# A change to a kernel

A Trainium2 kernel in Tile for eight cores. Each change is traced through the code before it is run; then its result is given, and at the end why.

## The inputs

From the reference program:

~~~python
kernel_name = 'mk_adaln_ffn_d1_seqx_r4_30d875'
~~~

The reference program's inputs, by name, type and shape, before any split over the cores:

~~~text
x: bfloat16 [2, 1024, 256]
cond_1024: bfloat16 [2, 256]
L0_cond_weight: bfloat16 [256, 256]
L0_ffn_router_w: bfloat16 [8, 256]
L0_ffn_router_b: bfloat16 [8]
L0_ffn_lang_w: bfloat16 [4, 256]
L0_ffn_lang_b: bfloat16 [4]
L0_ffn_w1: bfloat16 [8, 256, 1024]
L0_ffn_b1: bfloat16 [8, 1024]
L0_ffn_w2: bfloat16 [8, 1024, 256]
L0_ffn_b2: bfloat16 [8, 256]
~~~

## The kernel

This version passes the check below.

~~~python
from concourse import bass, mybir
from concourse.replica_groups import get_cc_xor_peer_info
P = 128
E = 8
J = 6
C = 16 * J
JG = 2
NG = J // JG
CG = 16 * JG
T = 2
D = 256
KD = 2
H = 1024
M = 8
NL = 4
J0 = 4
PARTS = ((1, 4), (4, 8))
PB = (128, 64)
LATE = range(J0 // JG, T * P // CG)
NGA = LATE[-1] + 1
F32 = mybir.dt.float32
BF = mybir.dt.bfloat16
ALU = mybir.AluOpType
ACTF = mybir.ActivationFunctionType
AX = mybir.AxisListType
ET = mybir.EngineType
ALL = ("core_a", "core_b", "hbm")
def input_shard_spec():
    return {
        "x": (None, ALL, None),
        "L0_ffn_w1": (ALL, None, None),
        "L0_ffn_b1": (ALL, None),
        "L0_ffn_w2": (ALL, None, None),
        "L0_ffn_b2": (ALL, None),
    }
def kernel(tc, ins, outs):
    nc = tc.nc
    out = outs[0]
    x = ins["x"]
    cond = ins["cond_1024"]
    W = ins["L0_cond_weight"]
    rw, rb = ins["L0_ffn_router_w"], ins["L0_ffn_router_b"]
    lw, lb = ins["L0_ffn_lang_w"], ins["L0_ffn_lang_b"]
    w1, b1, w2, b2 = ins["L0_ffn_w1"], ins["L0_ffn_b1"], ins["L0_ffn_w2"], ins["L0_ffn_b2"]
    G = [list(range(8))]
    V, A, PE, PL = nc.vector, nc.scalar, nc.tensor, nc.gpsimd
    with tc.sbuf_pool(name="sb", bufs=1) as sb, tc.psum_pool(name="ps", bufs=1) as ps:
        def st(shape, dt, name):
            return sb.tile(shape, dt, name=name)
        def pa(shape, dt):
            return ps.tile(shape, dt, name="pa", tag="pa", bufs=2)
        def pb(shape, dt):
            return ps.tile(shape, dt, name="pb", tag="pb", bufs=5)
        rx = [st([P, E, KD, CG], BF, f"rx{g}") for g in range(NG)]
        rxl = {g: st([P, E, KD, CG], BF, f"rxl{g}") for g in LATE}
        ry = [st([P, JG, D], BF, f"ry{g}") for g in range(NG)]
        ryl = {g: st([P, JG, D], BF, f"ryl{g}") for g in LATE}
        evl = [st([P, E, D], BF, f"evl{t}") for t in range(T)]
        fla = st([2 * E, E, 1], BF, "fla")
        ev = [st([P, E, D], BF, f"ev{t}") for t in range(T)]
        shared = [t[:] for t in rx + ry + ev + [fla]]
        shared_late = [t[:] for t in [*rxl.values()] + [*ryl.values()] + evl]
        engines = {ET.PE, ET.DVE, ET.Activation, ET.SP, ET.Pool}
        with tc.manual_schedule(engines=engines):
          with tc.collective(replica_groups=G, shared_outs=shared, sems=8) as cc:
            sx0, sx12, sy01, sy2, so0, *so1 = cc.sems
            Wn = st([P, KD, D], BF, "Wn")
            nc.sync.dma_start(out=Wn[:], in_=W.rearrange("(k p) o -> p k o", p=P))
            cn = st([T, D], BF, "cn")
            nc.scalar.dma_start(out=cn[:], in_=cond[:, :])
            Rn = st([12, D], BF, "Rn")
            nc.sync.dma_start(out=Rn[4:12, :], in_=rw[:, :])
            xn = st([P, T, D], BF, "xn")
            nc.sync.dma_start(out=xn[:], in_=x.rearrange("b p d -> p b d"))
            nc.sync.dma_start(out=Rn[0:4, :], in_=lw[:, :])
            eps = st([P, 1], F32, "eps")
            V.memset(eps[:], 1e-8)
            warm = st([P, 1], F32, "warm")
            A.activation(out=warm[:], in_=eps[:], func=ACTF.Sqrt)
            ones = st([P, P], BF, "ones")
            V.memset(ones[:], 1.0)
            nines = st([2, P], BF, "nines")
            V.memset(nines[:], 9.0)
            lp = st([P, T, NL + 1], F32, "lp")
            V.memset(lp[:], 0.0)
            ident = st([P, P], BF, "ident")
            V.memset(ident[:], 0.0)
            PL.affine_select(out=ident[:], in_=ident[:], compare_op=ALU.not_equal, fill=1.0, base=0, pattern=[[-1, P]], channel_multiplier=1)
            brow = st([2, 12], BF, "brow")
            V.memset(brow[:], 0.0)
            tie = st([2, E], F32, "tie")
            PL.iota(tie[:], pattern=[[1, E]], base=0, channel_multiplier=0, allow_small_or_imprecise_dtypes=True)
            V.tensor_scalar(out=brow[:, 4:12], in0=tie[:], scalar1=-(2.0 ** -20), scalar2=None, op0=ALU.mult)
            nc.sync.dma_start(out=brow[0:1, 0:4], in_=lb.rearrange("(o n) -> o n", o=1))
            nc.sync.dma_start(out=brow[0:1, 4:12], in_=rb.rearrange("(o n) -> o n", o=1))
            tri = st([P, P], BF, "tri")
            PL.affine_select(out=tri[:], in_=ones[:], compare_op=ALU.is_ge, fill=0.0, base=0, pattern=[[1, P]], channel_multiplier=-1)
            iot = st([P, T * P], BF, "iot")
            PL.iota(iot[:], pattern=[[1, T * P]], base=1, channel_multiplier=0, allow_small_or_imprecise_dtypes=True)
            crow = st([1, E, 16], BF, "crow")
            PL.iota(crow[:], pattern=[[0, E], [1, 16]], base=1, channel_multiplier=0, allow_small_or_imprecise_dtypes=True)
            jrow = st([P, JG * NGA], F32, "jrow")
            PL.iota(jrow[:], pattern=[[16, JG * NGA]], base=0, channel_multiplier=0, allow_small_or_imprecise_dtypes=True)
            lim = st([2 * E, T], F32, "lim")
            V.memset(lim[:, 0:1], 16.0 * J0)
            V.memset(lim[:, 1:2], 16.0 * J)
            sel = st([2 * E, 2, E, 16], BF, "sel")
            V.memset(sel[:], 0.0)
            for q in range(2):
                PL.affine_select(out=sel[:, q], in_=sel[:, q], compare_op=ALU.not_equal, fill=1.0, base=-E * q, pattern=[[-1, E], [0, 16]], channel_multiplier=1)
            w1s = st([P, KD, H], BF, "w1s")
            nc.sync.dma_start(out=w1s[:], in_=w1[0].rearrange("(k p) h -> p k h", p=P))
            b1n = st([M, P], BF, "b1n")
            nc.sync.dma_start(out=b1n[:], in_=b1[0].rearrange("(m p) -> m p", p=P))
            w2s = st([P, M, D], BF, "w2s")
            nc.sync.dma_start(out=w2s[:], in_=w2[0].rearrange("(m p) d -> p m d", p=P))
            b2s = st([P, D], BF, "b2s")
            nc.sync.dma_start(out=b2s[:], in_=b2.broadcast_to([P, D]))
            fill_ps = ps.tile([P, P], F32, name="fill", tag="fill", bufs=1)
            def filler(n):
                for _ in range(n):
                    PE.matmul(fill_ps[:], lhsT=ones[:], rhs=ones[:], start=True, stop=True)
            filler(18)
            pc = pa([P, KD, T], BF)
            for k in range(KD):
                PE.transpose(pc[:, k, :], cn[:, k * P:(k + 1) * P], ident[0:T, 0:T])
            csq = st([P, KD, T], BF, "csq")
            A.activation(out=csq[:], in_=pc[:], func=ACTF.Square, scale=1.0 / 16)
            W2q = st([P, KD, D], BF, "W2q")
            V.tensor_tensor(out=W2q[:], in0=Wn[:], in1=Wn[:], op=ALU.mult)
            ys = st([P, KD, T], F32, "ys")
            V.tensor_scalar(out=ys[:], in0=pc[:], scalar1=1.0 / 16, scalar2=None, op0=ALU.mult)
            pWT = [pb([P, D], BF) for k in range(KD)]
            def wt(oc, ic):
                PE.transpose(pWT[oc][:, ic * P:(ic + 1) * P], Wn[:, ic, oc * P:(oc + 1) * P], ident[:])
            wt(0, 0)
            wt(0, 1)
            pd = pb([P, KD, T], F32)
            for oc in range(KD):
                for ic in range(KD):
                    PE.matmul(pd[:, oc, :], lhsT=W2q[:, ic, oc * P:(oc + 1) * P], rhs=csq[:, ic, :], start=ic == 0, stop=ic == KD - 1)
            wt(1, 0)
            wt(1, 1)
            sq = st([P, KD, T], F32, "sq")
            A.activation(out=sq[:], in_=pd[:], func=ACTF.Sqrt, bias=eps[:, 0:1])
            WT = st([P, KD, D], BF, "WT")
            A.copy(out=WT[:, 1], in_=pWT[1][:])
            Wy = st([P, KD, T, D], BF, "Wy")
            def scaled(eng, k, t):
                eng.tensor_scalar(out=Wy[:, k, t, :], in0=Wn[:, k, :], scalar1=ys[:, k, t:t + 1], scalar2=None, op0=ALU.mult)
            scaled(PL, 0, 0)
            scaled(PL, 1, 0)
            scaled(PL, 0, 1)
            ysB = st([P, KD, T, 12], F32, "ysB")
            V.tensor_copy(out=ysB[:, :, :, 0:4], in_=ys[:].unsqueeze(3).broadcast_to([P, KD, T, 4]))
            V.tensor_scalar(out=ysB[:, :, :, 4:12], in0=ys[:].unsqueeze(3).broadcast_to([P, KD, T, 8]), scalar1=10.0, scalar2=None, op0=ALU.mult)
            V.tensor_copy(out=WT[:, 0], in_=pWT[0][:])
            dcol = st([P, KD, T], F32, "dcol")
            V.reciprocal(out=dcol[:], in_=sq[:])
            pRT = pa([P, KD, 12], BF)
            for k in range(KD):
                PE.transpose(pRT[:, k, :], Rn[:, k * P:(k + 1) * P], ident[0:12, 0:12])
            pxT = pb([P, KD, T, P], BF)
            for t in range(T):
                for k in range(KD):
                    PE.transpose(pxT[:, k, t, :], xn[:, t, k * P:(k + 1) * P], ident[:])
            xT = st([P, KD, T, P], BF, "xT")
            A.copy(out=xT[:], in_=pxT[:])
            A.activation(out=warm[:], in_=xT[:, 0, 0, 0:1], func=ACTF.Exp, scale=0.0)
            filler(3)
            RTb = pRT[:].unsqueeze(2).broadcast_to([P, KD, T, 12])
            dcb = dcol[:].unsqueeze(3).broadcast_to([P, KD, T, 12])
            dRh = st([P, KD, T, 12], BF, "dRh")
            V.tensor_tensor(out=dRh[:], in0=RTb, in1=dcb, op=ALU.mult)
            dRf = st([P, KD, T, 12], F32, "dRf")
            V.tensor_tensor(out=dRf[:], in0=RTb, in1=dcb, op=ALU.mult)
            scaled(V, 1, 1)
            dRl = st([P, KD, T, 12], BF, "dRl")
            V.tensor_tensor(out=dRl[:], in0=dRf[:], in1=dRh[:], op=ALU.subtract)
            dg = st([P, KD, T, P], BF, "dg")
            def diag(t):
                V.tensor_tensor(out=dg[:, :, t], in0=ident[:].unsqueeze(1).broadcast_to([P, KD, P]), in1=dcol[:, :, t:t + 1].broadcast_to([P, KD, P]), op=ALU.mult)
            diag(0)
            pM = pa([P, KD, T, 12], F32)
            for ic in range(KD):
                n = 0
                for part in (dRh, dRl):
                    for oc in range(KD):
                        PE.matmul(pM[:, ic], lhsT=WT[:, oc, ic * P:(ic + 1) * P], rhs=part[:, oc], start=n == 0, stop=n == 3)
                        n += 1
                    if ic == 0 and part is dRh:
                        filler(3)
            Mh = st([P, KD, T, 12], BF, "Mh")
            V.tensor_tensor(out=Mh[:], in0=pM[:], in1=ysB[:], op=ALU.mult)
            Mf = st([P, KD, T, 12], F32, "Mf")
            V.tensor_tensor(out=Mf[:], in0=pM[:], in1=ysB[:], op=ALU.mult)
            Ml = st([P, KD, T, 12], BF, "Ml")
            V.tensor_tensor(out=Ml[:], in0=Mf[:], in1=Mh[:], op=ALU.subtract)
            diag(1)
            pL = pa([P, T, 12], F32)
            PE.matmul(pL[:], lhsT=ones[0:2, :], rhs=brow[:].unsqueeze(1).broadcast_to([2, T, 12]), start=True, stop=False)
            PE.matmul(pL[:, :, 4:12], lhsT=nines[:], rhs=brow[:, 4:12].unsqueeze(1).broadcast_to([2, T, E]), start=False, stop=False)
            filler(1)
            pdr = [pb([P, D], F32) for t in range(T)]
            ph = [pb([P, D], F32) for t in range(T)]
            def d_matmul(t):
                for k in range(KD):
                    PE.matmul(pdr[t][:, k * P:(k + 1) * P], lhsT=ones[:], rhs=dg[:, k, t, :], start=True, stop=True)
            def h0_matmul(t):
                for k in range(KD):
                    PE.matmul(ph[t][:], lhsT=xT[:, k, t, :], rhs=Wy[:, k, t, :], start=k == 0, stop=k == 1)
            def logits(part):
                for t in range(T):
                    for k in range(KD):
                        PE.matmul(pL[:, t, :], lhsT=xT[:, k, t, :], rhs=part[:, k, t, :], start=False, stop=part is Ml and t == 1 and k == 1)
            drow = st([P, T, D], F32, "drow")
            d_matmul(0)
            A.copy(out=drow[:, 0, :], in_=pdr[0][:])
            filler(1)
            logits(Mh)
            filler(2)
            logits(Ml)
            h0_matmul(0)
            filler(8)
            d_matmul(1)
            pmisc = pa([P, 16], F32)
            PE.matmul(pmisc[:, 0:1], lhsT=crow[:].rearrange("p e c -> p (e c)"), rhs=ones[0:1, 0:1], start=True, stop=True)
            PE.matmul(pmisc[:, 8:16], lhsT=b1n[:], rhs=ident[0:M, 0:M], start=True, stop=True)
            h0_matmul(1)
            filler(3)
            h0 = st([P, T, D], BF, "h0")
            def h0_evac(t):
                V.tensor_tensor(out=h0[:, t, :], in0=ph[t][:], in1=drow[:, t, :], op=ALU.mult)
            nmx = st([P, T], F32, "nmx")
            V.tensor_reduce(out=nmx[:], in_=pL[:, :, 0:4], axis=AX.X, op=ALU.max, negate=True)
            for t in range(T):
                A.activation(out=lp[:, t, 0:4], in_=pL[:, t, 0:4], func=ACTF.Exp, bias=nmx[:, t:t + 1])
            A.copy(out=drow[:, 1, :], in_=pdr[1][:])
            misc = st([P, 16], F32, "misc")
            A.copy(out=misc[:, 0:1], in_=pmisc[:, 0:1])
            A.copy(out=misc[:, 8:16], in_=pmisc[:, 8:16])
            cst = st([P, JG * NGA], F32, "cst")
            PL.tensor_scalar(out=cst[:], in0=jrow[:], scalar1=misc[:, 0:1], scalar2=None, op0=ALU.add)
            h0_evac(0)
            A.activation(out=warm[:], in_=lp[:, 1, 0:1], func=ACTF.Gelu)
            ew = st([P, T, 4], F32, "ew")
            V.tensor_tensor(out=ew[:], in0=lp[:, :, 0:4], in1=lp[:, :, 1:5], op=ALU.add)
            sl = st([P, T], F32, "sl")
            V.tensor_reduce(out=sl[:], in_=lp[:, :, 0:4], axis=AX.X, op=ALU.add)
            rl = st([P, T, E], F32, "rl")
            for t in range(T):
                V.scalar_tensor_tensor(
                    out=rl[:, t, :].rearrange("p (a i) -> p a i", a=2),
                    in0=pL[:, t, 4:12].rearrange("p (a i) -> p a i", a=2), scalar=sl[:, t:t + 1],
                    in1=ew[:, t, :].unsqueeze(1).broadcast_to([P, 2, 4]), op0=ALU.mult, op1=ALU.add)
            mx = st([P, T, 8], F32, "mx")
            for t in range(T):
                V.max(out=mx[:, t, :], in_=rl[:, t, :])
            mask = st([P, T, E], BF, "mask")
            V.tensor_tensor(out=mask[:], in0=rl[:], in1=mx[:, :, 1:2].broadcast_to([P, T, E]), op=ALU.is_ge)
            rs = st([P, T], F32, "rs")
            V.reciprocal(out=rs[:], in_=sl[:])
            h0_evac(1)
            z = st([P, T], F32, "z")
            PL.tensor_tensor(out=z[:].unsqueeze(2), in0=mx[:, :, 0:1], in1=mx[:, :, 1:2], op=ALU.subtract)
            PL.tensor_tensor(out=z[:], in0=z[:], in1=rs[:], op=ALU.mult)
            th = st([P, T], F32, "th")
            A.activation(out=th[:], in_=z[:], func=ACTF.Tanh, scale=0.05)
            hm = st([P, T, E], F32, "hm")
            PL.tensor_scalar(out=hm[:], in0=mask[:], scalar1=0.5, scalar2=None, op0=ALU.mult)
            filler(2)
            pp = pa([P, T, E], F32)
            PE.matmul(pp[:, 0, :], lhsT=tri[:], rhs=mask[:, 0, :], start=True, stop=True)
            PE.matmul(pp[:, 1, :], lhsT=ones[:], rhs=mask[:, 0, :], start=True, stop=False)
            PE.matmul(pp[:, 1, :], lhsT=tri[:], rhs=mask[:, 1, :], start=False, stop=True)
            pos = st([P, T, E, 2], BF, "pos")
            V.tensor_tensor(out=pos[:], in0=pp[:].unsqueeze(3).broadcast_to([P, T, E, 2]), in1=mask[:].unsqueeze(3).broadcast_to([P, T, E, 2]), op=ALU.mult)
            filler(6)
            Dm = [st([P, T, E, CG], BF, f"Dm{g}") for g in range(NG)]
            def tiles(g):
                return range(T) if g * JG < J0 else range(1, T)
            def one_hot(g):
                for t in tiles(g):
                    V.tensor_tensor(
                        out=Dm[g][:, t].rearrange("p e (c r) -> p e c r", r=2),
                        in0=iot[:, g * CG:(g + 1) * CG].rearrange("p (c r) -> p c r", r=2).unsqueeze(1).broadcast_to([P, E, CG // 2, 2]),
                        in1=pos[:, t].unsqueeze(2).broadcast_to([P, E, CG // 2, 2]), op=ALU.is_equal)
            snd = [st([P, E, KD, CG], BF, f"snd{g}") for g in range(NG)]
            pD = {}
            def dispatch(g):
                for k in range(KD):
                    pD[g, k] = pb([P, E, CG], F32)
                for t in tiles(g):
                    for k in range(KD):
                        PE.matmul(pD[g, k][:], lhsT=h0[:, t, k * P:(k + 1) * P], rhs=Dm[g][:, t], start=t == tiles(g)[0], stop=t == 1)
            def send_x(g):
                V.tensor_copy(out=snd[g][:, :, 0, :], in_=pD[g, 0][:])
                A.copy(out=snd[g][:, :, 1, :], in_=pD[g, 1][:])
                n = cc.remote_dma_broadcast_einops(rx[g][:], snd[g][:], remote_sem=sx12 if g else sx0, rearrange="R P S k c -> S P R k c")
                if g == 0:
                    cc.wait_inc(sx0, n, acquire=[rx[0][:]])
                elif g == NG - 1:
                    cc.wait_inc(sx12, n * (NG - 1), acquire=[r[:] for r in rx[1:]])
            gm = st([P, T, E], F32, "gm")
            pg = st([P, T, 2 * E], BF, "pg")
            one_hot(0)
            V.tensor_tensor(out=gm[:], in0=rl[:], in1=mx[:, :, 0:1].broadcast_to([P, T, E]), op=ALU.is_ge)
            PL.tensor_tensor(out=gm[:], in0=gm[:], in1=hm[:], op=ALU.subtract)
            PL.tensor_tensor(out=gm[:], in0=gm[:], in1=th[:].unsqueeze(2).broadcast_to([P, T, E]), op=ALU.mult)
            PL.tensor_tensor(out=pg[:, :, E:2 * E], in0=gm[:], in1=hm[:], op=ALU.add)
            A.copy(out=pg[:, :, 0:E], in_=pos[:, :, :, 0])
            dispatch(0)
            one_hot(1)
            dispatch(1)
            send_x(0)
            ppg = pa([2 * E, T, P], BF)
            for t in range(T):
                PE.transpose(ppg[:, t, :], pg[:, t, :], ident[:])
            one_hot(2)
            dispatch(2)
            send_x(1)
            pgT = st([2 * E, T, P], BF, "pgT")
            posB = st([P, T, P], BF, "posB")
            gateB = st([P, T, P], BF, "gateB")
            St = st([P, J, T, P], BF, "St")
            A.copy(out=pgT[:], in_=ppg[:])
            send_x(2)
            filler(4)
            ppb = [pa([P, T, P], F32) for q in range(2)]
            for q in range(2):
                PE.matmul(ppb[q][:], lhsT=sel[:, q].rearrange("p e c -> p (e c)"), rhs=pgT[:], start=True, stop=True)
            V.tensor_copy(out=posB[:], in_=ppb[0][:])
            V.tensor_copy(out=gateB[:], in_=ppb[1][:])
            top = st([2 * E, T], F32, "top")
            over = st([2 * E, T], F32, "over")
            flag = st([2 * E, 1], BF, "flag")
            anyf = st([2 * E, 1], BF, "anyf")
            flagi = st([1, 1], mybir.dt.int32, "flagi")
            def send_flag():
                V.tensor_reduce(out=top[:], in_=pgT[:], axis=AX.X, op=ALU.max)
                V.tensor_tensor(out=over[:], in0=top[:], in1=lim[:], op=ALU.is_gt)
                V.tensor_tensor(out=flag[:], in0=over[:, 0:1], in1=over[:, 1:2], op=ALU.max)
                cc.remote_dma_broadcast_einops(fla[:], flag[:], remote_sem=sy01, repeat="R p f -> S p R f")
            def sum_flags():
                V.tensor_reduce(out=anyf[:], in_=fla[:, :, 0], axis=AX.X, op=ALU.max)
                pf = pa([1, 1], F32)
                PE.matmul(pf[:], lhsT=anyf[:], rhs=ones[0:2 * E, 0:1], start=True, stop=True)
                V.tensor_copy(out=flagi[:], in_=pf[:])
            def smat(j):
                t0 = 0 if j < J0 else 1
                V.scalar_tensor_tensor(out=St[:, j, t0:], in0=posB[:, t0:], scalar=cst[:, j:j + 1], in1=gateB[:, t0:], op0=ALU.is_equal, op1=ALU.mult)
            h1 = [st([P, M, JG, E, 16], BF, f"h1{g}") for g in range(NG)]
            y = [st([P, JG, D], BF, f"y{g}") for g in range(NG)]
            def mm1(g, m):
                p1 = pb([P, E, CG], F32)
                for k in range(KD):
                    PE.matmul(p1[:], lhsT=w1s[:, k, m * P:(m + 1) * P], rhs=rx[g][:, :, k, :], start=k == 0, stop=k == 1)
                A.activation(out=h1[g][:, m].rearrange("p j s c -> p s j c"), in_=p1[:].rearrange("p s (j c) -> p s j c", c=16), func=ACTF.Gelu, bias=misc[:, 8 + m:9 + m])
            def mm2_part(g, j, p2, m0, m1):
                p2 = pb([P, D], F32) if p2 is None else p2
                for m in range(m0, m1):
                    PE.matmul(p2[:], lhsT=h1[g][:, m, j], rhs=w2s[:, m, :], start=m == 0, stop=m == M - 1)
                if m1 == M:
                    V.tensor_tensor(out=y[g][:, j, :], in0=p2[:], in1=b2s[:], op=ALU.add)
                return p2
            def mm2(g, j):
                mm2_part(g, j, None, 0, M)
            def send_y(g):
                n = cc.remote_dma_broadcast_einops(ry[g][:], y[g][:], remote_sem=sy01 if g < NG - 1 else sy2, rearrange="R (S c) j d -> S (R c) j d")
                if g == NG - 2:
                    cc.wait_inc(sy01, n * NG, acquire=[fla[:]] + [r[:] for r in ry[:NG - 1]])
                elif g == NG - 1:
                    cc.wait_inc(sy2, n, acquire=[ry[g][:]])
            osb = [st([P, D], BF, f"osb{t}") for t in range(T)]
            tiles_last = (J0 // JG - 1, NG - 1)
            def combine(po, t, g, c0, c1):
                for j in range(JG):
                    PE.matmul(po[:], lhsT=St[:, g * JG + j, t, :], rhs=ry[g][:, j, c0:c1], start=t == 0 and g == j == 0, stop=g == tiles_last[t] and j == JG - 1)
            def store(eng, t, p0, p1, a, b):
                eng.dma_start(out=out[t, a * P:b * P, :].rearrange("(r p) d -> p r d", p=P)[p0:p1], in_=ev[t][p0:p1, a:b, :])
            def send_o(t):
                n = PB[t]
                for arm in tc.SwitchCoreId([ET.Pool, ET.SP, ET.Activation], n=512):
                    rank = arm.logical % E
                    peers = [get_cc_xor_peer_info(arm.logical - rank + r, r, node_id_4=arm.node_id_4) for r in range(1, E)]
                    if rank:
                        to = peers[rank - 1]
                        q = [q for q, (a, b) in enumerate(PARTS) if a <= rank < b][0]
                        cc.remote_dma(ev[t][0:n, rank, :], osb[t][0:n, :], remote_sem=so1[q] if t else so0, pid=to.peer_pid, routing_id=to.peer_routing_id, dma_engine_mask=to.peer_dma_mask)
                    if n < P and rank:
                        cc.remote_dma_broadcast_einops(ev[t][n:, :, :], osb[t][n:, :], remote_sem=so1[-1], repeat="R P d -> S P R d")
                    if rank == 0:
                        nc.sync.dma_start(out=out[t, 0:P, :], in_=osb[t][:])
                        for q, (a, b) in enumerate(PARTS if t else ((1, E),)):
                            cc.wait_inc(so1[q] if t else so0, sum(p.peer_dma_mask.bit_count() for p in peers[a - 1:b - 1]), acquire=[ev[t][0:n, a:b, :]])
                            store(nc.scalar if t and q else nc.sync, t, 0, n, a, b)
                    if n < P:
                        cc.wait_inc(so1[-1], 2 * (E - 1), acquire=[ev[t][n:, 1:, :]])
                        if rank == 0:
                            store(nc.sync, t, n, P, 1, E)
            for m in range(8):
                mm1(0, m)
            for m in range(3):
                mm1(1, m)
            mm2(0, 0)
            smat(0)
            smat(1)
            send_flag()
            for m in range(3, 6):
                mm1(1, m)
            mm2(0, 1)
            send_y(0)
            smat(2)
            smat(3)
            for m in range(6, 8):
                mm1(1, m)
            mm1(2, 0)
            mm1(2, 1)
            mm2(1, 0)
            mm2(1, 1)
            send_y(1)
            smat(4)
            smat(5)
            for m in range(2, 8):
                mm1(2, m)
            p2 = mm2_part(2, 0, None, 0, 2)
            po = pa([P, D], F32)
            combine(po, 0, 0, 0, D)
            combine(po, 0, 1, 0, D)
            V.tensor_tensor(out=osb[0][:], in0=po[:], in1=xn[:, 0, :], op=ALU.add)
            send_o(0)
            mm2_part(2, 0, p2, 2, M)
            mm2(2, 1)
            send_y(2)
            sum_flags()
            half = [pb([P, P], F32) for c in range(2)]
            for c in range(2):
                PE.matmul(half[c][:], lhsT=ident[:], rhs=xn[:, 1, c * P:(c + 1) * P], start=True, stop=False)
                for g in range(NG - 1):
                    combine(half[c], 1, g, c * P, (c + 1) * P)
            for c in range(2):
                combine(half[c], 1, NG - 1, c * P, (c + 1) * P)
            V.tensor_copy(out=osb[1][:, 0:P], in_=half[0][:])
            A.copy(out=osb[1][:, P:], in_=half[1][:])
            send_o(1)
          late = nc.values_load(flagi[0:1, 0:1], engines=[*engines], min_val=0, max_val=2 * E)
          with tc.If(late > 0):
              with tc.collective(replica_groups=G, shared_outs=shared_late, sems=3) as cc:
                lx, ly, lo = cc.sems
                Dl = st([P, T, E, CG], BF, "Dl")
                Sl = st([P, JG * NGA, T, P], BF, "Sl")
                def tiles_late(g):
                    return range(1) if g < NG else range(T)
                for g in LATE:
                    for t in tiles_late(g):
                        V.tensor_tensor(
                            out=Dl[:, t].rearrange("p e (c r) -> p e c r", r=2),
                            in0=iot[:, g * CG:(g + 1) * CG].rearrange("p (c r) -> p c r", r=2).unsqueeze(1).broadcast_to([P, E, CG // 2, 2]),
                            in1=pos[:, t].unsqueeze(2).broadcast_to([P, E, CG // 2, 2]), op=ALU.is_equal)
                    sndl = st([P, E, KD, CG], BF, f"sndl{g}")
                    for k in range(KD):
                        pl = pb([P, E, CG], F32)
                        for t in tiles_late(g):
                            PE.matmul(pl[:], lhsT=h0[:, t, k * P:(k + 1) * P], rhs=Dl[:, t], start=t == 0, stop=t == tiles_late(g)[-1])
                        V.tensor_copy(out=sndl[:, :, k, :], in_=pl[:])
                    n = cc.remote_dma_broadcast_einops(rxl[g][:], sndl[:], remote_sem=lx, rearrange="R P S k c -> S P R k c")
                    for j in range(g * JG, (g + 1) * JG):
                        for t in tiles_late(g):
                            V.scalar_tensor_tensor(out=Sl[:, j, t], in0=posB[:, t], scalar=cst[:, j:j + 1], in1=gateB[:, t], op0=ALU.is_equal, op1=ALU.mult)
                cc.wait_inc(lx, n * len(LATE), acquire=[rxl[g][:] for g in LATE])
                for g in LATE:
                    hl = st([P, M, JG, E, 16], BF, f"hl{g}")
                    yl = st([P, JG, D], BF, f"yl{g}")
                    for m in range(M):
                        p1 = pb([P, E, CG], F32)
                        for k in range(KD):
                            PE.matmul(p1[:], lhsT=w1s[:, k, m * P:(m + 1) * P], rhs=rxl[g][:, :, k, :], start=k == 0, stop=k == 1)
                        A.activation(out=hl[:, m].rearrange("p j s c -> p s j c"), in_=p1[:].rearrange("p s (j c) -> p s j c", c=16), func=ACTF.Gelu, bias=misc[:, 8 + m:9 + m])
                    for j in range(JG):
                        p2 = pb([P, D], F32)
                        for m in range(M):
                            PE.matmul(p2[:], lhsT=hl[:, m, j], rhs=w2s[:, m, :], start=m == 0, stop=m == M - 1)
                        V.tensor_tensor(out=yl[:, j, :], in0=p2[:], in1=b2s[:], op=ALU.add)
                    n = cc.remote_dma_broadcast_einops(ryl[g][:], yl[:], remote_sem=ly, rearrange="R (S c) j d -> S (R c) j d")
                cc.wait_inc(ly, n * len(LATE), acquire=[ryl[g][:] for g in LATE])
                for t in range(T):
                    mine = [(g, j) for g in LATE for j in range(JG) if t in tiles_late(g)]
                    pl = pa([P, D], F32)
                    for g, j in mine:
                        PE.matmul(pl[:], lhsT=Sl[:, g * JG + j, t, :], rhs=ryl[g][:, j, :], start=(g, j) == mine[0], stop=(g, j) == mine[-1])
                    ol = st([P, D], BF, f"ol{t}")
                    V.tensor_tensor(out=ol[:], in0=pl[:], in1=osb[t][:], op=ALU.add)
                    n = cc.remote_dma_broadcast_einops(evl[t][:], ol[:], remote_sem=lo, repeat="R P d -> S P R d")
                cc.wait_inc(lo, n * T, acquire=[e[:] for e in evl])
                for t in range(T):
                    nc.sync.dma_start(out=out[t].rearrange("(r p) d -> p r d", p=P), in_=evl[t][:])
~~~

## The check

Each version is built for the chip and then run in the instruction-level simulator with its race detector on. The run must end, and the outputs must be finite and agree with the reference within bounds. A version can fail by a data race, a semaphore race, a deadlock, NaN or inf, wrong values, a read of memory that it has not written, or a refusal by the build. The simulator fills memory that was never written with NaN and refuses most reads of bytes that still belong to an earlier tile. Tile gives a tile its slot at its first write; tiles of one tag take their slots in the order in which the code first writes them, while other ready work may be reordered; a deadlock over slots is found when the kernel is built. The race detector takes semaphore waits and drains, with what follows from them, as order. Queue order serves between TensorE's matmuls and transposes, except in the row-tile case below; on another engine it does not order a compute instruction's write after an earlier compute instruction's read, whatever the distance. It also counts as data races, when nothing orders them, two engines on one PSUM bank and 32-partition quadrant, reads included; two matmuls from different row tiles of one tiling mode into one bank and quadrant; and two Pool instructions in which different Q7 cores both read or both write the same 16 partitions, the cores being counted from each operand's start partition. A wait on an engine's compute instruction covers its earlier compute instructions. Most reads of SBUF or PSUM bytes last written under another tensor's name are refused, padding included.

## Change 1, to the kernel above

~~~diff
--- before.py
+++ after.py
@@ -70,13 +70,15 @@
             nc.scalar.dma_start(out=cn[:], in_=cond[:, :])
             Rn = st([12, D], BF, "Rn")
             nc.sync.dma_start(out=Rn[4:12, :], in_=rw[:, :])
+            nc.sync.dma_start(out=Rn[0:4, :], in_=lw[:, :])
             xn = st([P, T, D], BF, "xn")
             nc.sync.dma_start(out=xn[:], in_=x.rearrange("b p d -> p b d"))
-            nc.sync.dma_start(out=Rn[0:4, :], in_=lw[:, :])
             eps = st([P, 1], F32, "eps")
-            V.memset(eps[:], 1e-8)
+            V.memset(eps[:], 0.0)
+            mhalf = st([P, KD, T], F32, "mhalf")
+            V.memset(mhalf[:], -0.5)
             warm = st([P, 1], F32, "warm")
-            A.activation(out=warm[:], in_=eps[:], func=ACTF.Sqrt)
+            A.activation(out=warm[:], in_=eps[:], func=ACTF.Exp)
             ones = st([P, P], BF, "ones")
             V.memset(ones[:], 1.0)
             nines = st([2, P], BF, "nines")
@@ -135,46 +137,44 @@
                 PE.transpose(pWT[oc][:, ic * P:(ic + 1) * P], Wn[:, ic, oc * P:(oc + 1) * P], ident[:])
             wt(0, 0)
             wt(0, 1)
+            wt(1, 0)
             pd = pb([P, KD, T], F32)
             for oc in range(KD):
                 for ic in range(KD):
                     PE.matmul(pd[:, oc, :], lhsT=W2q[:, ic, oc * P:(oc + 1) * P], rhs=csq[:, ic, :], start=ic == 0, stop=ic == KD - 1)
-            wt(1, 0)
             wt(1, 1)
-            sq = st([P, KD, T], F32, "sq")
-            A.activation(out=sq[:], in_=pd[:], func=ACTF.Sqrt, bias=eps[:, 0:1])
+            pRT = pa([P, KD, 12], BF)
+            for k in range(KD):
+                PE.transpose(pRT[:, k, :], Rn[:, k * P:(k + 1) * P], ident[0:12, 0:12])
             WT = st([P, KD, D], BF, "WT")
+            A.copy(out=WT[:, 0], in_=pWT[0][:])
             A.copy(out=WT[:, 1], in_=pWT[1][:])
+            vcol = st([P, KD, T], F32, "vcol")
+            V.tensor_scalar(out=vcol[:], in0=pd[:], scalar1=1e-8, scalar2=None, op0=ALU.add)
+            dcol = st([P, KD, T], F32, "dcol")
+            PL.tensor_tensor(out=dcol[:], in0=vcol[:], in1=mhalf[:], op=ALU.pow)
+            ysB = st([P, KD, T, 12], F32, "ysB")
+            PL.tensor_copy(out=ysB[:, :, :, 0:4], in_=ys[:].unsqueeze(3).broadcast_to([P, KD, T, 4]))
+            PL.tensor_scalar(out=ysB[:, :, :, 4:12], in0=ys[:].unsqueeze(3).broadcast_to([P, KD, T, 8]), scalar1=10.0, scalar2=None, op0=ALU.mult)
             Wy = st([P, KD, T, D], BF, "Wy")
             def scaled(eng, k, t):
                 eng.tensor_scalar(out=Wy[:, k, t, :], in0=Wn[:, k, :], scalar1=ys[:, k, t:t + 1], scalar2=None, op0=ALU.mult)
             scaled(PL, 0, 0)
             scaled(PL, 1, 0)
             scaled(PL, 0, 1)
-            ysB = st([P, KD, T, 12], F32, "ysB")
-            V.tensor_copy(out=ysB[:, :, :, 0:4], in_=ys[:].unsqueeze(3).broadcast_to([P, KD, T, 4]))
-            V.tensor_scalar(out=ysB[:, :, :, 4:12], in0=ys[:].unsqueeze(3).broadcast_to([P, KD, T, 8]), scalar1=10.0, scalar2=None, op0=ALU.mult)
-            V.tensor_copy(out=WT[:, 0], in_=pWT[0][:])
-            dcol = st([P, KD, T], F32, "dcol")
-            V.reciprocal(out=dcol[:], in_=sq[:])
-            pRT = pa([P, KD, 12], BF)
-            for k in range(KD):
-                PE.transpose(pRT[:, k, :], Rn[:, k * P:(k + 1) * P], ident[0:12, 0:12])
-            pxT = pb([P, KD, T, P], BF)
+            pxT = [pb([P, KD, P], BF) for t in range(T)]
+            xT = [st([P, KD, P], BF, f"xT{t}") for t in range(T)]
             for t in range(T):
                 for k in range(KD):
-                    PE.transpose(pxT[:, k, t, :], xn[:, t, k * P:(k + 1) * P], ident[:])
-            xT = st([P, KD, T, P], BF, "xT")
-            A.copy(out=xT[:], in_=pxT[:])
-            A.activation(out=warm[:], in_=xT[:, 0, 0, 0:1], func=ACTF.Exp, scale=0.0)
-            filler(3)
+                    PE.transpose(pxT[t][:, k, :], xn[:, t, k * P:(k + 1) * P], ident[:])
+                A.copy(out=xT[t][:], in_=pxT[t][:])
+            filler(1)
             RTb = pRT[:].unsqueeze(2).broadcast_to([P, KD, T, 12])
             dcb = dcol[:].unsqueeze(3).broadcast_to([P, KD, T, 12])
             dRh = st([P, KD, T, 12], BF, "dRh")
             V.tensor_tensor(out=dRh[:], in0=RTb, in1=dcb, op=ALU.mult)
             dRf = st([P, KD, T, 12], F32, "dRf")
             V.tensor_tensor(out=dRf[:], in0=RTb, in1=dcb, op=ALU.mult)
-            scaled(V, 1, 1)
             dRl = st([P, KD, T, 12], BF, "dRl")
             V.tensor_tensor(out=dRl[:], in0=dRf[:], in1=dRh[:], op=ALU.subtract)
             dg = st([P, KD, T, P], BF, "dg")
@@ -208,11 +208,11 @@
                     PE.matmul(pdr[t][:, k * P:(k + 1) * P], lhsT=ones[:], rhs=dg[:, k, t, :], start=True, stop=True)
             def h0_matmul(t):
                 for k in range(KD):
-                    PE.matmul(ph[t][:], lhsT=xT[:, k, t, :], rhs=Wy[:, k, t, :], start=k == 0, stop=k == 1)
+                    PE.matmul(ph[t][:], lhsT=xT[t][:, k, :], rhs=Wy[:, k, t, :], start=k == 0, stop=k == 1)
             def logits(part):
                 for t in range(T):
                     for k in range(KD):
-                        PE.matmul(pL[:, t, :], lhsT=xT[:, k, t, :], rhs=part[:, k, t, :], start=False, stop=part is Ml and t == 1 and k == 1)
+                        PE.matmul(pL[:, t, :], lhsT=xT[t][:, k, :], rhs=part[:, k, t, :], start=False, stop=part is Ml and t == 1 and k == 1)
             drow = st([P, T, D], F32, "drow")
             d_matmul(0)
             A.copy(out=drow[:, 0, :], in_=pdr[0][:])
@@ -231,6 +231,7 @@
             h0 = st([P, T, D], BF, "h0")
             def h0_evac(t):
                 V.tensor_tensor(out=h0[:, t, :], in0=ph[t][:], in1=drow[:, t, :], op=ALU.mult)
+            scaled(V, 1, 1)
             nmx = st([P, T], F32, "nmx")
             V.tensor_reduce(out=nmx[:], in_=pL[:, :, 0:4], axis=AX.X, op=ALU.max, negate=True)
             for t in range(T):
~~~

### Trace

1. The hunks, in order.
   - The `Rn[0:4]` load moves ahead of the `xn` load on the sync queue. `eps` becomes 0.0, `mhalf` [128,2,2] of -0.5 is new, and the warm-up is Exp instead of Sqrt.
   - `wt(1, 0)` moves ahead of the `pd` matmuls, and `pRT` (tag `pa`) moves up behind `wt(1, 1)`.
   - `sq` and the reciprocal go. `vcol` on VectorE and a `pow` on Pool now make `dcol`. `ysB` moves to Pool and `WT[:, 0]` to ScalarE.
   - `pxT` and `xT` split into one tile per t (tag `pb` for `pxT`), with a ScalarE copy each. The Exp warm goes and a filler shrinks from 3 to 1.
   - `scaled(V, 1, 1)` leaves the place behind `dRf`.
   - `h0_matmul` and `logits` index `xT[t][:, k, :]`.
   - `scaled(V, 1, 1)` reappears behind `def h0_evac`.

2. Loads and constants. `Rn` rows 0:4 and 4:12 are disjoint and both are traced before the transposes of `Rn`. Does anything else use `eps` as 1e-8? The only other reader was the `sq` activation, which is gone; the epsilon is now the immediate in `scalar1=1e-8`. Exp of 0 is 1, written to `warm`, which nothing numeric reads. Closed.

3. Tag `pb`, five slots. First writes now come in the order `pWT[0]`, `pWT[1]`, `pd`, `pxT[0]`, `pxT[1]`, then `pdr[0]`, `ph[0]`, `pdr[1]`, `ph[1]`.
   - The first five fill the five slots.
   - `pdr[0]`, the sixth, needs one of them released. The reader of `pWT[0]` is `A.copy(out=WT[:, 0], in_=pWT[0][:])`, traced earlier and waiting only on PE work already issued.
   - `ph[0]`, `pdr[1]` and `ph[1]` each need one more released; the `WT[:, 1]` copy, `vcol` and the copy of `xT[0]` serve.
   
   Every release comes from code before the claim, so no cycle forms.

4. Tag `pa`, two slots: `pc`, `pRT`, `pM`, `pL`, `pmisc`. `pRT` takes the second slot as before, only sooner. `pM` needs `pc` released by `csq` and `ys`; `pL` needs `pRT` released by `dRh` and `dRf`; both readers precede the claims. Each `pxT[t]` is 2*128 bf16 = 512 bytes, within a bank. `pRT[:, k, :]` is 12 elements at byte 0 or 24, even length on a 4-byte start, which fits the pairing rule the Trainium skill's PSUM page states for 2-byte transposes. Closed.

5. New Pool operands. `vcol`, `mhalf`, `dcol`, `ys` and `ysB` are all SBUF, so the ban on PSUM for GpSimd is met; `pd` is read by VectorE. Is `pow` legal on Pool? The Trainium skill does not say; nothing printed shows a refusal. The value is (v + 1e-8)^-0.5, the same quantity as the reciprocal of the square root. `vcol` and `mhalf` are written before it is traced. Each Pool instruction here covers partitions 0 to 127 from start 0, so each core reads and writes its own 16 partitions. Closed as far as the lines show.

6. `ysB` on Pool. Its source `ys` is written by VectorE earlier, and its readers `Mh` and `Mf` come later on VectorE, so Tile records a RAW edge and puts a semaphore there. All 12 columns are written, 0:4 and 4:12. Closed.

7. The split `xT`. For t=0, k=0 and 1 are transposed into `pxT[0]`, then copied to `xT[0]`; the same for t=1. Both readers use `xT[t][:, k, :]`, [128,128], as before. The removed Exp warm read `xT[:, 0, 0, 0:1]` of the old tile, so no stale reference stays. Closed.

8. Who writes `Wy`? It has four blocks (k, t).
   - `scaled(PL, 0, 0)`, `scaled(PL, 1, 0)` and `scaled(PL, 0, 1)` write (0,0), (1,0) and (0,1).
   - (1,1) is written only by `scaled(V, 1, 1)`, at its new place.
   
   The reader is `PE.matmul(ph[t][:], lhsT=xT[t][:, k, :], rhs=Wy[:, k, t, :], ...)`.
   - `h0_matmul(0)` takes (0,0) and (1,0): written.
   - `h0_matmul(1)`, k=0 takes (0,1): written. k=1 takes (1,1).
   
   Does the write come first? The traced sequence is `d_matmul(1)`, the `pmisc` matmuls, `h0_matmul(1)`, `filler(3)`, `h0 = st(...)`, `def h0_evac`, and only then `scaled(V, 1, 1)`. The function `h0_matmul` is called, not merely defined, before that line.

9. Could the dependency tracking turn this round? Edges follow trace order: at the matmul, block (1,1) has no earlier writer, so no RAW edge exists. The later VectorE write gets a WAR edge on the matmul and must wait for it. So every schedule has the matmul read `Wy[:, 1, 1, :]`, 256 bf16 per partition, unwritten. `Wy` is a single-buffered tile under its own name, with its slot taken at the Pool write, so no earlier content of that name can stand in.

10. What is met first? The moving operand of that matmul is memory this kernel never wrote. If it went on, the NaN fill would pass into `ph[1]`, `h0[:, 1]` and the tokens of tile 1. The read itself comes ahead of any NaN in an output.

11. Remaining places. `scaled(V, 1, 1)` reads `Wn` and `ys`, both ready, and its WAR edge is on a matmul traced earlier, so it cannot hang. The remote sends, `sx0` to `so1` and the late branch are untouched by the diff.

12. Weighing. The `pow` on Pool is an open but unsupported doubt; slots, banks and the split tiles close. The read of `Wy[:, 1, 1, :]` ahead of its only write is certain on every schedule. The forecast is a failure by a read of never-written memory, with NaN as its nearest alternative form.

Verdict before the run: it reads memory that it has not written, or goes out of bounds (chance of passing: 3 in 100).

### Result

The version read memory that it had not written, or went out of bounds.

~~~text
concourse.bass_interp.WorkerFailure: Worker process crashed during simulation: 1 (exit code 1), 2 (exit code 1), 3 (exit code 1), 4 (exit code 1), 5 (exit code 1), 6 (exit code 1), 7 (exit code 1), 8 (exit code 1)
Worker 1 raised RuntimeError: Attempt to read data for sbuf tensor Wy_240 (id: 59) accessed memory that's uninitialized
(The other workers' errors are in this exception's `raised`, and on stderr.)
~~~

## Trying a fix

Steps 8 and 9 found this fault. The message's sbuf tensor `Wy_240` (id 59) is the tile `Wy`, whose block (1,1) `h0_matmul(1)` reads before its only write. The repair must trace `scaled(V, 1, 1)` ahead of that call, still late in VectorE's stream.

~~~diff
--- before.py
+++ after.py
@@ -227,4 +227,5 @@
             PE.matmul(pmisc[:, 0:1], lhsT=crow[:].rearrange("p e c -> p (e c)"), rhs=ones[0:1, 0:1], start=True, stop=True)
             PE.matmul(pmisc[:, 8:16], lhsT=b1n[:], rhs=ident[0:M, 0:M], start=True, stop=True)
+            scaled(V, 1, 1)
             h0_matmul(1)
             filler(3)
@@ -232,5 +233,4 @@
             def h0_evac(t):
                 V.tensor_tensor(out=h0[:, t, :], in0=ph[t][:], in1=drow[:, t, :], op=ALU.mult)
-            scaled(V, 1, 1)
             nmx = st([P, T], F32, "nmx")
             V.tensor_reduce(out=nmx[:], in_=pL[:, :, 0:4], axis=AX.X, op=ALU.max, negate=True)
~~~

The matmul now has a recorded earlier writer and waits for it. VectorE's order is unchanged, since only PE work and definitions lie between the two places; the write still follows `diag(1)` and precedes `nmx`. It needs only `Wn` and `ys`, so the new wait closes no cycle, and no slot is added. The remaining risk is a hidden fault in the Pool `pow`, whose values feed the routing comparisons. A pass is likely. Chance of passing: 89 in 100.

The patched version passed the check.

The run confirms that the patched version passes; it was not run on a chip. The patch cures the fault: block (1,1) now has a traced writer ahead of its reader. It gives up no part of the change's later placement in VectorE's traced order, since no VectorE instruction lies between the two places. By the code, a place directly behind `diag(1)` would also serve. The hunks were tested together, so neither is proven alone.

## Why change 1 failed

The deciding rule comes from the language and shows in the code's order: dependencies follow the traced order. A reader waits only for writers traced before it, and a write traced after a read waits for that read. A call's place in the trace counts, not the place of its definition. In the passing kernel, the call behind `dRf` put the write ahead of both `h0_matmul` calls.

A chip would be harmed: by the code, the matmul would take whatever bytes lay there into `ph[1]`, hence `h0[:, 1]`. That is not run.

The trace in hindsight. The forecast was right. Step 8 decided it, and step 9 showed that no schedule can reverse the two accesses. Both steps hold. Step 5 left `pow` on Pool as an open doubt; the patched version keeps that line and passes, so the build and the simulator accept it, while the chip is not run. The same pass bears out the `pb` and `pa` slot orders of steps 3 and 4 for the check. No second fault appeared.

To carry over. When a write to one block of a shared tile is moved later, list every block's writer and check that it still precedes the call, not the definition, of the helper that reads the block.
